# A change to a kernel

A Trainium2 kernel in raw Bass. Each change is traced through the code before it is run; then its result is given, and at the end why.

## The inputs

The reference program's inputs, by name, type and shape:

~~~text
x: float32 [64, 128, 256]
ctx_512: float32 [64, 128, 128]
fside_BxSxS_0: float32 [64, 128, 128]
L0_xattn_a_ln1_g: float32 [256]
L0_xattn_a_ln1_b: float32 [256]
L0_xattn_a_ln2_g: float32 [128]
L0_xattn_a_ln2_b: float32 [128]
L0_xattn_a_Wq: float32 [256, 256]
L0_xattn_a_bq: float32 [256]
L0_xattn_a_Wk: float32 [128, 256]
L0_xattn_a_bk: float32 [256]
L0_xattn_a_Wv: float32 [128, 256]
L0_xattn_a_bv: float32 [256]
L0_xattn_a_Wo: float32 [256, 256]
L0_xattn_a_bo: float32 [256]
L0_xattn_v_ln1_g: float32 [256]
L0_xattn_v_ln1_b: float32 [256]
L0_xattn_v_ln2_g: float32 [128]
L0_xattn_v_ln2_b: float32 [128]
L0_xattn_v_Wq: float32 [256, 256]
L0_xattn_v_bq: float32 [256]
L0_xattn_v_Wk: float32 [128, 256]
L0_xattn_v_bk: float32 [256]
L0_xattn_v_Wv: float32 [128, 256]
L0_xattn_v_bv: float32 [256]
L0_xattn_v_Wo: float32 [256, 256]
L0_xattn_v_bo: float32 [256]
L0_xattn_ln_g: float32 [256]
L0_xattn_ln_b: float32 [256]
L0_xattn_fc_W: float32 [256, 256]
L0_xattn_fc_b: float32 [256]
~~~

## The kernel

This version passes the check below.

~~~python
import concourse.bass as bass
from concourse import mybir
from contextlib import ExitStack
FP32 = mybir.dt.float32
F32R = mybir.dt.float32r
ALU = mybir.AluOpType
ACT = mybir.ActivationFunctionType
AX = mybir.AxisListType
EPS = 1e-5
P = 128
RING = 4
def xattn_kernel(nc, x, ctx_in, fside, w_q, w_kv, w_o, fc_w, vector_cols, bias_rows, out):
    B, S, DT = x.shape
    E = w_q.shape[2]
    KT = DT // P
    KE = E // P
    PAIRS = B // 2
    SCALE = float(E) ** -0.5
    NORMS, BIASES = 8, 12
    LN1, LN2, LNF = (0, 3), (2, 5), 6
    BO, BFC = (0, 1), 2
    x_pairs = x.rearrange("(p b) s d -> p s b d", b=2)
    c_pairs = ctx_in.rearrange("(p b) s d -> p s b d", b=2)
    f_pairs = fside.rearrange("(p b) s d -> p s b d", b=2)
    out_pairs = out.rearrange("(p b) s d -> p s b d", b=2)
    es = ExitStack()
    with es:
        def sb(name, shape, dt=FP32):
            return es.enter_context(nc.sbuf_tensor(name, shape, dt))
        def pb(name):
            return es.enter_context(nc.psum_tensor(name, [P, 512], FP32))
        def sem(name):
            return es.enter_context(nc.semaphore(name))
        ident = sb("ident", [P, P])
        mean_dt = sb("mean_dt", [P, P])
        mean_dc = sb("mean_dc", [P, P])
        minus_half = sb("minus_half", [P, 6])
        eps = sb("eps", [P, 6])
        one = sb("one", [P, 6])
        cols = sb("cols", [P, 2 * NORMS + BIASES])
        shift_less_gain = sb("shift_less_gain", [P, NORMS])
        bias_cols = cols[:, 2 * NORMS:2 * NORMS + BIASES].rearrange("p (a i) -> p a i", a=2)
        rows = sb("rows", [1, 3, E])
        wq = sb("wq", [P, 2, KT, E])
        wkv = sb("wkv", [P, 2, 2, E])
        wo = sb("wo", [P, 2, KE, DT])
        wf = sb("wf", [P, KT, DT])
        gained_q = sb("gained_q", [P, 2, KT, E])
        gained_kv = sb("gained_kv", [P, 2, 2, E])
        row_sum = sb("row_sum", [P, 2, 6])
        added_row = sb("added_row", [P, 2, 6])
        scaled_f = sb("scaled_f", [P, KT, DT])
        f2 = sb("f2", [P, KT, DT])
        q2T = sb("q2T", [P, 2, KE, DT])
        k2T = sb("k2T", [P, 2, KE, P])
        v2T = sb("v2T", [P, 2, KE, P])
        m_hi = sb("m_hi", [P, 2, KT, P], F32R)
        m_lo = sb("m_lo", [P, 2, KT, P], F32R)
        o_hi = sb("o_hi", [P, 2, DT], F32R)
        o_lo = sb("o_lo", [P, 2, DT], F32R)
        f_hi = sb("f_hi", [P, KT, DT], F32R)
        f_lo = sb("f_lo", [P, KT, DT], F32R)
        x_all = sb("x_all", [P, PAIRS, 2, DT])
        raw = sb("raw", [P, RING, 2, 2, P])
        cn = sb("cn", [P, RING, 2, 2, P])
        y = sb("y", [P, RING, 2, DT])
        in_bn = sb("in_bn", [P, 2, 6, 6])
        in_mv = sb("in_mv", [P, 2, 6, 2])
        in_var_eps = sb("in_var_eps", [P, 2, 6])
        in_rstd = sb("in_rstd", [P, 2, 6])
        in_mean_rstd = sb("in_mean_rstd", [P, 2, 6])
        in_offset = sb("in_offset", [P, 2, 6])
        y_bn = sb("y_bn", [P, 2, 2, 6])
        y_mv = sb("y_mv", [P, 2, 2, 2])
        y_var_eps = sb("y_var_eps", [P, 2, 2])
        y_rstd = sb("y_rstd", [P, 2, 2])
        y_mean_rstd = sb("y_mean_rstd", [P, 2, 2])
        y_offset = sb("y_offset", [P, 2, 2])
        xn = sb("xn", [P, 2, 2, DT])
        xT_hi = [sb(f"xT_hi{s}", [P, KT, 2 * P], F32R) for s in range(2)]
        xT_lo = [sb(f"xT_lo{s}", [P, KT, 2 * P], F32R) for s in range(2)]
        cT = sb("cT", [P, 2, 2, 2, P])
        uT = sb("uT", [P, 2, 2, 2, P])
        neg_max = sb("neg_max", [P, 2, 4])
        exps = sb("exps", [P, 2, 4, P])
        exp_sum = sb("exp_sum", [P, 2, 4])
        inv_sum = sb("inv_sum", [P, 2, 4])
        attn = sb("attn", [P, 2, 4, P])
        attnT = sb("attnT", [P, 2, 4, P])
        acT_hi = [sb(f"acT_hi{s}", [P, 4, P], F32R) for s in range(2)]
        acT_lo = [sb(f"acT_lo{s}", [P, 4, P], F32R) for s in range(2)]
        yn = sb("yn", [P, 2, 2, DT])
        yT_hi = [sb(f"yT_hi{s}", [P, KT, 2, P], F32R) for s in range(2)]
        yT_lo = [sb(f"yT_lo{s}", [P, KT, 2, P], F32R) for s in range(2)]
        result = sb("result", [P, 2, 2, DT])
        bank_xT, bank_cT, bank_s, bank_pT = pb("bank_xT"), pb("bank_cT"), pb("bank_s"), pb("bank_pT")
        bank_ac, bank_u, bank_y, bank_f = pb("bank_ac"), pb("bank_u"), pb("bank_y"), pb("bank_f")
        ident_made, consts_made, half_made = sem("ident_made"), sem("consts_made"), sem("half_made")
        cols_in, rows_in = sem("cols_in"), sem("rows_in")
        wq_in, wkv_in, wo_in, wf_in = sem("wq_in"), sem("wkv_in"), sem("wo_in"), sem("wf_in")
        diff_made, q_gained, kv_gained = sem("diff_made"), sem("q_gained"), sem("kv_gained")
        sums_made, sums_biased, rows_made = sem("sums_made"), sem("sums_biased"), sem("rows_made")
        q_turned, k_turned, v_turned = sem("q_turned"), sem("k_turned"), sem("v_turned")
        q2T_made, k2T_made, v2T_made = sem("q2T_made"), sem("k2T_made"), sem("v2T_made")
        f_scaled, f_means_made, f_folded = sem("f_scaled"), sem("f_means_made"), sem("f_folded")
        m_made, o_made = sem("m_made"), sem("o_made")
        hi_made, lo_made = sem("hi_made"), sem("lo_made")
        loaded = [sem(f"loaded{s}") for s in range(RING)]
        stored = [sem(f"stored{s}") for s in range(2)]
        in_bn_done, in_mv_done = sem("in_bn_done"), sem("in_mv_done")
        in_var_done, in_rstd_done = sem("in_var_done"), sem("in_rstd_done")
        in_prod_done, in_norm_ready = sem("in_prod_done"), sem("in_norm_ready")
        y_bn_done, y_mv_done = sem("y_bn_done"), sem("y_mv_done")
        y_var_done, y_rstd_done = sem("y_var_done"), sem("y_rstd_done")
        y_prod_done, y_norm_ready = sem("y_prod_done"), sem("y_norm_ready")
        xn_ready, cn_ready, yn_ready = sem("xn_ready"), sem("cn_ready"), sem("yn_ready")
        xT_done, cT_done, s_done, pT_done = sem("xT_done"), sem("cT_done"), sem("s_done"), sem("pT_done")
        ac_done, u_done, y_done, yT_done, f_done = (sem(n) for n in (
            "ac_done", "u_done", "y_done", "yT_done", "f_done"))
        xhi_ready, xlo_ready, cT_ready, uT_ready = (sem(n) for n in (
            "xhi_ready", "xlo_ready", "cT_ready", "uT_ready"))
        max_ready, exp_ready, inv_ready, attn_ready = (sem(n) for n in (
            "max_ready", "exp_ready", "inv_ready", "attn_ready"))
        attnT_ready, achi_ready, aclo_ready = sem("attnT_ready"), sem("achi_ready"), sem("aclo_ready")
        y_ready, yhi_ready, ylo_ready, out_ready = (sem(n) for n in (
            "y_ready", "yhi_ready", "ylo_ready", "out_ready"))
        def is_pair(p):
            return not isinstance(p, int) or 0 <= p < PAIRS
        def wait_pairs(eng, semaphore, count):
            if not isinstance(count, int) or count > 0:
                eng.wait_ge(semaphore, count)
        def run_periods(eng, period, behind, ahead, skip=0, before={}):
            first = behind + skip
            rounds = (PAIRS - ahead - first) // RING
            after = first + rounds * RING
            for t in range(-ahead, first):
                before.get(t, lambda: None)()
                period(t, t)
            with eng.Fori(first, after - RING + 1, RING) as base:
                for j in range(RING):
                    period(base + j, first + j)
            for t in range(after, PAIRS + behind):
                period(t, t)
        q_banks, bank_k, bank_v, bank_sums = (bank_xT, bank_pT), bank_cT, bank_s, bank_ac
        bank_m, bank_o, bank_fm = bank_u, bank_y, bank_f
        block = es.enter_context(nc.Block())
        @block.sync
        def _(sp):
            sp.dma_start(cols[:, :], vector_cols).then_inc(cols_in, 16)
            def load(p, s):
                wait_pairs(sp, cn_ready, p - RING + 1)
                arrived = loaded[s % RING]
                sp.dma_start(x_all[:, bass.ds(p, 1), :, :], x_pairs[bass.ds(p, 1)].rearrange("p s b d -> s p b d")).then_inc(arrived, 16)
                sp.dma_start(raw[:, s % RING, 0, :, :], c_pairs[bass.ds(p, 1)].rearrange("p s b d -> s (p b) d")).then_inc(arrived, 16)
                sp.dma_start(raw[:, s % RING, 1, :, :], f_pairs[bass.ds(p, 1)].rearrange("p s b d -> s (p b) d")).then_inc(arrived, 16)
            def period(t, s):
                if is_pair(t - 4):
                    sp.wait_ge(out_ready, t - 4 + 1)
                    sp.dma_start(out_pairs[bass.ds(t - 4, 1)].rearrange("p s b d -> s (p b) d"),
                                 result[:, s % 2, :, :]).then_inc(stored[s % 2], 16)
                if is_pair(t + 5):
                    load(t + 5, s + 5)
            def load_wq_wkv():
                sp.dma_start(wq[:, :, :, :], w_q.rearrange("a (k p) e -> p a k e", p=P)).then_inc(wq_in, 16)
                sp.dma_start(wkv[:, :, :, :], w_kv.rearrange("a i p e -> p a i e")).then_inc(wkv_in, 16)
            def load_wo():
                sp.dma_start(rows[:, :, :], bias_rows).then_inc(rows_in, 16)
                sp.dma_start(wo[:, :, :, :], w_o.rearrange("a (k p) d -> p a k d", p=P)).then_inc(wo_in, 16)
            def load_wf():
                sp.dma_start(wf[:, :, :], fc_w.rearrange("(k p) d -> p k d", p=P)).then_inc(wf_in, 16)
            run_periods(sp, period, 4, 5, before={-4: load_wq_wkv, -3: load_wo, -2: load_wf})
            for s in range(2):
                sp.wait_ge(stored[s], 16 * (PAIRS // 2))
        @block.gpsimd
        def _(pool):
            pool.memset(ident[:, :], 0.0).then_inc(ident_made, 1)
            pool.memset(eps[:, :], EPS)
            pool.memset(one[:, :], 1.0)
            pool.memset(minus_half[:, :], -0.5).then_inc(half_made, 1)
            pool.wait_ge(ident_made, 1)
            pool.affine_select(out=ident[:, :], in_=ident[:, :], compare_op=ALU.not_equal, fill=1.0,
                               base=0, pattern=[[-1, P]], channel_multiplier=1).then_inc(ident_made, 1)
            def norm_scalars(p, mv, mv_done, var_eps, var_done, rstd, rstd_done, prod, prod_done, offset, ready):
                pool.wait_ge(mv_done, p + 1)
                rows = var_eps.shape[1]
                pool.tensor_tensor(var_eps, mv[:, :, 1], eps[:, 0:rows], ALU.add).then_inc(var_done, 1)
                pool.wait_ge(var_done, p + 1)
                pool.tensor_tensor(rstd, var_eps, minus_half[:, 0:rows], ALU.pow).then_inc(rstd_done, 1)
                pool.wait_ge(rstd_done, p + 1)
                pool.tensor_tensor(prod, mv[:, :, 0], rstd, ALU.mult).then_inc(prod_done, 1)
                pool.wait_ge(prod_done, p + 1)
                pool.tensor_tensor(offset, one[:, 0:rows], prod, ALU.subtract).then_inc(ready, 1)
            pool.wait_ge(half_made, 1)
            def period(t, s):
                if is_pair(t + 2):
                    p, w = t + 2, s % 2
                    wait_pairs(pool, xn_ready, p - 1)
                    norm_scalars(p, in_mv[:, w], in_mv_done, in_var_eps[:, w], in_var_done, in_rstd[:, w],
                                 in_rstd_done, in_mean_rstd[:, w], in_prod_done, in_offset[:, w], in_norm_ready)
                    pool.wait_ge(in_norm_ready, p + 1)
                    wait_pairs(pool, ac_done, p - 3)
                if is_pair(t - 2):
                    w = s % 2
                    norm_scalars(t - 2, y_mv[:, w], y_mv_done, y_var_eps[:, w], y_var_done, y_rstd[:, w],
                                 y_rstd_done, y_mean_rstd[:, w], y_prod_done, y_offset[:, w], y_norm_ready)
                if is_pair(t + 2):
                    w, r = s % 2, (s + 2) % RING
                    for a in range(2):
                        for b in range(2):
                            i = 2 + 2 * a + b
                            last = pool.tensor_scalar(cn[:, r, a, b, :], raw[:, r, a, b, :], in_rstd[:, w, i:i + 1],
                                                      in_offset[:, w, i:i + 1], ALU.mult, ALU.add)
                    last.then_inc(cn_ready, 1)
                if is_pair(t):
                    w = s % 2
                    pool.wait_ge(inv_ready, t + 1)
                    wait_pairs(pool, pT_done, t - 1)
                    pool.tensor_tensor(attn[:, w], exps[:, w], inv_sum[:, w].unsqueeze(2).to_broadcast([P, 4, P]),
                                       ALU.mult).then_inc(attn_ready, 1)
            run_periods(pool, period, 2, 2)
        @block.scalar
        def _(act):
            def make_q2T():
                act.wait_ge(rows_made, 2)
                for a in range(2):
                    act.wait_ge(q_turned, a + 1)
                    for e in range(KE):
                        act.activation(q2T[:, a, e, :], q_banks[a][:, e * DT:(e + 1) * DT], ACT.Identity,
                                       bias=added_row[:, a, e:e + 1]).then_inc(q2T_made, 1)
            def make_m_hi():
                act.wait_ge(m_made, 1)
                act.activation(flat(m_hi), bank_m[:, :], ACT.Copy, scale=SCALE).then_inc(hi_made, 1)
            def make_v2T():
                act.wait_ge(v_turned, 1)
                for a in range(2):
                    for e in range(KE):
                        at = (a * KE + e) * P
                        act.activation(v2T[:, a, e, :], bank_v[:, at:at + P], ACT.Identity,
                                       bias=added_row[:, a, 4 + e:5 + e]).then_inc(v2T_made, 1)
            def make_o_f_hi():
                act.wait_ge(o_made, 1)
                act.activation(flat(o_hi), bank_o[:, :], ACT.Copy).then_inc(hi_made, 1)
                act.wait_ge(f_folded, 1)
                act.activation(flat(f_hi), flat(f2), ACT.Copy).then_inc(hi_made, 1)
            make_q2T()
            def period(t, s):
                w, v = s % 2, (s + 1) % 2
                if is_pair(t - 3):
                    act.wait_ge(yT_done, t - 3 + 1)
                    act.activation(flat(yT_hi[v]), bank_ac[:, :], ACT.Copy).then_inc(yhi_ready, 1)
                if is_pair(t + 1):
                    act.wait_ge(xT_done, t + 1 + 1)
                    wait_pairs(act, u_done, t + 1 - 1)
                    act.activation(flat(xT_hi[v]), bank_xT[:, :], ACT.Copy).then_inc(xhi_ready, 1)
                if is_pair(t - 1):
                    act.wait_ge(pT_done, t - 1 + 1)
                    wait_pairs(act, ac_done, t - 1 - 1)
                    act.activation(flat(attnT[:, v]), bank_pT[:, :], ACT.Copy).then_inc(attnT_ready, 1)
                if is_pair(t + 1):
                    act.wait_ge(cT_done, t + 1 + 1)
                    wait_pairs(act, s_done, t + 1 - 1)
                    act.activation(flat(cT[:, v]), bank_cT[:, :], ACT.Copy).then_inc(cT_ready, 1)
                if is_pair(t + 2):
                    act.wait_ge(in_norm_ready, t + 2 + 1)
                    wait_pairs(act, xT_done, t + 2 - 1)
                    for b in range(2):
                        last = act.activation(xn[:, w, b, :], x_all[:, bass.ds(t + 2, 1), b, :], ACT.Identity,
                                              bias=in_offset[:, w, b:b + 1], scale=in_rstd[:, w, b:b + 1])
                    last.then_inc(xn_ready, 1)
                if is_pair(t - 1):
                    act.wait_ge(ac_done, t - 1 + 1)
                    wait_pairs(act, y_done, t - 1 - 1)
                    act.activation(flat(acT_hi[v]), bank_ac[:, :], ACT.Copy).then_inc(achi_ready, 1)
                if is_pair(t):
                    act.wait_ge(max_ready, t + 1)
                    wait_pairs(act, attn_ready, t - 1)
                    for i in range(4):
                        last = act.activation(exps[:, w, i, :], bank_s[:, i * P:(i + 1) * P], ACT.Exp,
                                              bias=neg_max[:, w, i:i + 1], accum_out=exp_sum[:, w, i:i + 1])
                    last.then_inc(exp_ready, 1)
                if is_pair(t + 1):
                    act.wait_ge(u_done, t + 1 + 1)
                    wait_pairs(act, s_done, t + 1 - 1)
                    act.activation(flat(uT[:, v]), bank_u[:, :], ACT.Copy).then_inc(uT_ready, 1)
                if is_pair(t - 2):
                    act.wait_ge(y_norm_ready, t - 2 + 1)
                    for b in range(2):
                        last = act.activation(yn[:, w, b, :], y[:, (s - 2) % RING, b, :], ACT.Identity,
                                              bias=y_offset[:, w, b:b + 1], scale=y_rstd[:, w, b:b + 1])
                    last.then_inc(yn_ready, 1)
            run_periods(act, period, 3, 2, before={-1: make_m_hi, 0: make_v2T, 1: make_o_f_hi})
        @block.vector
        def _(dve):
            dve.memset(mean_dt[:, :], 1.0 / DT)
            dve.memset(mean_dc[:, :], 1.0 / P).then_inc(consts_made, 1)
            dve.wait_ge(cols_in, 16)
            dve.tensor_tensor(shift_less_gain[:, :], cols[:, NORMS:2 * NORMS], cols[:, 0:NORMS],
                              ALU.subtract).then_inc(diff_made, 1)
            def make_m_operands():
                dve.wait_ge(wq_in, 16)
                for a in range(2):
                    for k in range(KT):
                        last = dve.tensor_scalar(gained_q[:, a, k, :], wq[:, a, k, :],
                                                 cols[:, LN1[a] + k:LN1[a] + k + 1], None, ALU.mult)
                    last.then_inc(q_gained, 1)
                dve.wait_ge(wkv_in, 16)
                for a in range(2):
                    last = dve.tensor_scalar(gained_kv[:, a], wkv[:, a], cols[:, LN2[a]:LN2[a] + 1], None, ALU.mult)
                last.then_inc(kv_gained, 1)
                dve.wait_ge(sums_made, 1)
                dve.tensor_tensor(row_sum[:, :, :], bank_sums[:, 0:BIASES].rearrange("p (a i) -> p a i", a=2), bias_cols,
                                  ALU.add).then_inc(sums_biased, 1)
                dve.wait_ge(sums_biased, 1)
                dve.tensor_scalar(added_row[:, :, 0:KE], row_sum[:, :, 0:KE], 1.0 / DT, None,
                                  ALU.mult).then_inc(rows_made, 1)
                dve.tensor_scalar(added_row[:, :, KE:6], row_sum[:, :, KE:6], 1.0 / P, None,
                                  ALU.mult).then_inc(rows_made, 1)
                dve.wait_ge(rows_made, 2)
                dve.wait_ge(k_turned, 1)
                for a in range(2):
                    for e in range(KE):
                        at = (a * KE + e) * P
                        last = dve.tensor_scalar(k2T[:, a, e, :], bank_k[:, at:at + P],
                                                 added_row[:, a, KE + e:KE + e + 1], None, ALU.add)
                last.then_inc(k2T_made, 1)
            def make_m_lo():
                dve.wait_ge(hi_made, 1)
                dve.scalar_tensor_tensor(flat(m_lo), bank_m[:, :], SCALE, flat(m_hi).bitcast(FP32),
                                         ALU.mult, ALU.subtract).then_inc(lo_made, 1)
            def make_o_f_lo():
                dve.wait_ge(wf_in, 16)
                for k in range(KT):
                    last = dve.tensor_scalar(scaled_f[:, k, :], wf[:, k, :],
                                             shift_less_gain[:, LNF + k:LNF + k + 1], None, ALU.mult)
                last.then_inc(f_scaled, 1)
                dve.wait_ge(f_means_made, 1)
                for k in range(KT):
                    last = dve.scalar_tensor_tensor(f2[:, k, :], wf[:, k, :], cols[:, LNF + k:LNF + k + 1],
                                                    bank_fm[:, 0:DT], ALU.mult, ALU.add)
                last.then_inc(f_folded, 1)
                dve.wait_ge(hi_made, 2)
                dve.tensor_tensor(flat(o_lo), bank_o[:, :], flat(o_hi).bitcast(FP32), ALU.subtract).then_inc(lo_made, 1)
                dve.wait_ge(hi_made, 3)
                dve.tensor_tensor(flat(f_lo), flat(f2), flat(f_hi).bitcast(FP32), ALU.subtract).then_inc(lo_made, 1)
            def period(t, s):
                w, v, r = s % 2, (s + 1) % 2, s % RING
                if is_pair(t - 2):
                    dve.wait_ge(y_bn_done, t - 2 + 1)
                    wait_pairs(dve, y_norm_ready, t - 2 - 1)
                if is_pair(t - 4):
                    p = t - 4
                    dve.wait_ge(f_done, p + 1)
                    wait_pairs(dve, stored[w], 8 * (p - w))
                    dve.tensor_tensor(flat(result[:, w]), bank_f[:, :], flat(y[:, r]), ALU.add).then_inc(out_ready, 1)
                if is_pair(t - 2):
                    for b in range(2):
                        last = dve.bn_aggr(y_mv[:, w, b, :], y_bn[:, w, b, :])
                    last.then_inc(y_mv_done, 1)
                if is_pair(t - 3):
                    dve.wait_ge(yhi_ready, t - 3 + 1)
                    dve.tensor_tensor(flat(yT_lo[v]), bank_ac[:, :], flat(yT_hi[v]).bitcast(FP32),
                                      ALU.subtract).then_inc(ylo_ready, 1)
                if is_pair(t + 1):
                    dve.wait_ge(xhi_ready, t + 1 + 1)
                    dve.tensor_tensor(flat(xT_lo[v]), bank_xT[:, :], flat(xT_hi[v]).bitcast(FP32),
                                      ALU.subtract).then_inc(xlo_ready, 1)
                if is_pair(t):
                    dve.wait_ge(s_done, t + 1)
                    wait_pairs(dve, exp_ready, t - 1)
                    dve.tensor_reduce(neg_max[:, w], bank_s[:, :].rearrange("p (i k) -> p i k", i=4), AX.X, ALU.max,
                                      negate=True).then_inc(max_ready, 1)
                if is_pair(t + 3):
                    dve.wait_ge(loaded[(s + 3) % RING], 12 * (t + 3 - (s + 3) % RING) + 48)
                    for b in range(2):
                        dve.bn_stats(in_bn[:, v, b, :], x_all[:, bass.ds(t + 3, 1), b, :])
                if is_pair(t - 1):
                    dve.wait_ge(achi_ready, t - 1 + 1)
                    dve.tensor_tensor(flat(acT_lo[v]), bank_ac[:, :], flat(acT_hi[v]).bitcast(FP32),
                                      ALU.subtract).then_inc(aclo_ready, 1)
                if is_pair(t + 3):
                    for i in range(4):
                        last = dve.bn_stats(in_bn[:, v, 2 + i, :], raw[:, (s + 3) % RING, i // 2, i % 2, :])
                    last.then_inc(in_bn_done, 1)
                    wait_pairs(dve, in_norm_ready, t + 3 - 1)
                    dve.wait_ge(in_bn_done, t + 3 + 1)
                if is_pair(t):
                    dve.wait_ge(exp_ready, t + 1)
                    wait_pairs(dve, attn_ready, t - 1)
                    dve.reciprocal(inv_sum[:, w], exp_sum[:, w]).then_inc(inv_ready, 1)
                if is_pair(t + 3):
                    for i in range(6):
                        last = dve.bn_aggr(in_mv[:, v, i, :], in_bn[:, v, i, :])
                    last.then_inc(in_mv_done, 1)
                if is_pair(t - 1):
                    p = t - 1
                    dve.wait_ge(y_done, p + 1)
                    dve.tensor_tensor(y[:, (s - 1) % RING], bank_y[:, :].rearrange("p (b d) -> p b d", b=2),
                                      x_all[:, bass.ds(p, 1), :, :].rearrange("p o b d -> p (o b) d"),
                                      ALU.add).then_inc(y_ready, 1)
                    dve.wait_ge(y_ready, p + 1)
                    for b in range(2):
                        last = dve.bn_stats(y_bn[:, v, b, :], y[:, (s - 1) % RING, b, :])
                    last.then_inc(y_bn_done, 1)
            run_periods(dve, period, 4, 3, skip=2, before={-2: make_m_operands, -1: make_m_lo, 1: make_o_f_lo})
        @block.tensor
        def _(pe):
            pe.wait_ge(diff_made, 1)
            pe.wait_ge(wq_in, 16)
            for a in range(2):
                for e in range(KE):
                    for k in range(KT):
                        pe.matmul(bank_sums[:, 6 * a + e:6 * a + e + 1], wq[:, a, k, e * P:(e + 1) * P],
                                  shift_less_gain[:, LN1[a] + k:LN1[a] + k + 1], start=(k == 0), stop=(k == KT - 1))
            pe.wait_ge(ident_made, 2)
            for a in range(2):
                pe.wait_ge(q_gained, a + 1)
                for e in range(KE):
                    for k in range(KT):
                        at = (e * KT + k) * P
                        last = pe.transpose(q_banks[a][:, at:at + P], gained_q[:, a, k, e * P:(e + 1) * P], ident[:, :])
                last.then_inc(q_turned, 1)
            pe.wait_ge(wkv_in, 16)
            for a in range(2):
                for i in range(2):
                    for e in range(KE):
                        at = 6 * a + KE * (1 + i) + e
                        last = pe.matmul(bank_sums[:, at:at + 1], wkv[:, a, i, e * P:(e + 1) * P],
                                         shift_less_gain[:, LN2[a]:LN2[a] + 1], start=True, stop=True)
            last.then_inc(sums_made, 1)
            pe.wait_ge(kv_gained, 1)
            for i, (bank, done) in enumerate(((bank_k, k_turned), (bank_v, v_turned))):
                for a in range(2):
                    for e in range(KE):
                        at = (a * KE + e) * P
                        last = pe.transpose(bank[:, at:at + P], gained_kv[:, a, i, e * P:(e + 1) * P], ident[:, :])
                last.then_inc(done, 1)
            pe.wait_ge(k2T_made, 1)
            for a in range(2):
                pe.wait_ge(q2T_made, KE * (a + 1))
                for k in range(KT):
                    at = (a * KT + k) * P
                    for e in range(KE):
                        last = pe.matmul(bank_m[:, at:at + P], q2T[:, a, e, k * P:(k + 1) * P], k2T[:, a, e, :],
                                         start=(e == 0), stop=(e == KE - 1))
            last.then_inc(m_made, 1)
            def make_f_and_o():
                pe.wait_ge(consts_made, 1)
                pe.wait_ge(rows_in, 16)
                pe.wait_ge(f_scaled, 1)
                for k in range(KT):
                    pe.matmul(bank_fm[:, 0:DT], mean_dt[:, :], scaled_f[:, k, :], start=(k == 0), stop=False)
                pe.matmul(bank_fm[:, 0:DT], mean_dt[0:1, :], rows[0:1, BFC, :], start=False,
                          stop=True).then_inc(f_means_made, 1)
                pe.wait_ge(wo_in, 16)
                pe.wait_ge(v2T_made, 2 * KE)
                for a in range(2):
                    o = bank_o[:, a * DT:(a + 1) * DT]
                    for e in range(KE):
                        pe.matmul(o, v2T[:, a, e, :], wo[:, a, e, :], start=(e == 0), stop=False)
                    last = pe.matmul(o, mean_dc[0:1, :], rows[0:1, BO[a], :], start=False, stop=True)
                last.then_inc(o_made, 1)
            def period(t, s):
                w, v = s % 2, (s + 1) % 2
                if is_pair(t + 1):
                    p = t + 1
                    pe.wait_ge(xn_ready, p + 1)
                    wait_pairs(pe, xlo_ready, p)
                    for k in range(KT):
                        for b in range(2):
                            at = (2 * k + b) * P
                            last = pe.transpose(bank_xT[:, at:at + P], xn[:, v, b, k * P:(k + 1) * P], ident[:, :])
                    last.then_inc(xT_done, 1)
                if is_pair(t - 1):
                    pe.wait_ge(attn_ready, t - 1 + 1)
                    wait_pairs(pe, attnT_ready, t - 1)
                    for i in range(4):
                        last = pe.transpose(bank_pT[:, i * P:(i + 1) * P], attn[:, v, i, :], ident[:, :])
                    last.then_inc(pT_done, 1)
                if is_pair(t + 1):
                    p, r = t + 1, (s + 1) % RING
                    pe.wait_ge(cn_ready, p + 1)
                    wait_pairs(pe, cT_ready, p)
                    for a in range(2):
                        for b in range(2):
                            at = (2 * a + b) * P
                            last = pe.transpose(bank_cT[:, at:at + P], cn[:, r, a, b, :], ident[:, :])
                    last.then_inc(cT_done, 1)
                if is_pair(t):
                    pe.wait_ge(cT_ready, t + 1)
                    pe.wait_ge(uT_ready, t + 1)
                    if isinstance(t, int) and t == 0:
                        pe.wait_ge(v2T_made, 2 * KE)
                    wait_pairs(pe, exp_ready, t)
                    for a in range(2):
                        for b in range(2):
                            at = (2 * a + b) * P
                            last = pe.matmul(bank_s[:, at:at + P], uT[:, w, a, b, :], cT[:, w, a, b, :],
                                             start=True, stop=True)
                    last.then_inc(s_done, 1)
                if is_pair(t - 1):
                    pe.wait_ge(attnT_ready, t - 1 + 1)
                    wait_pairs(pe, ylo_ready, t - 2)
                    for i in range(4):
                        last = pe.matmul(bank_ac[:, i * P:(i + 1) * P], cn[:, (s - 1) % RING, i // 2, i % 2, :],
                                         attnT[:, v, i, :], start=True, stop=True)
                    last.then_inc(ac_done, 1)
                if isinstance(t, int) and t == -1:
                    pe.wait_ge(lo_made, 1)
                if is_pair(t + 1):
                    pe.wait_ge(xhi_ready, t + 1 + 1)
                    wait_pairs(pe, uT_ready, t + 1)
                    for a in range(2):
                        u = bank_u[:, a * 2 * P:(a + 1) * 2 * P]
                        for k in range(KT):
                            pe.matmul(u, m_hi[:, a, k, :], xT_hi[v][:, k, :], start=(k == 0), stop=False)
                            pe.matmul(u, m_lo[:, a, k, :], xT_hi[v][:, k, :], start=False, stop=False)
                        if a == 0:
                            pe.wait_ge(xlo_ready, t + 1 + 1)
                        for k in range(KT):
                            last = pe.matmul(u, m_hi[:, a, k, :], xT_lo[v][:, k, :], start=False, stop=(k == KT - 1))
                    last.then_inc(u_done, 1)
                if isinstance(t, int) and t == 1:
                    pe.wait_ge(lo_made, 3)
                if is_pair(t - 1):
                    pe.wait_ge(achi_ready, t - 1 + 1)
                    wait_pairs(pe, y_ready, t - 1)
                    for b in range(2):
                        o = bank_y[:, b * DT:(b + 1) * DT]
                        for a in range(2):
                            pe.matmul(o, acT_hi[v][:, 2 * a + b, :], o_hi[:, a, :], start=(a == 0), stop=False)
                            pe.matmul(o, acT_hi[v][:, 2 * a + b, :], o_lo[:, a, :], start=False, stop=False)
                        if b == 0:
                            pe.wait_ge(aclo_ready, t - 1 + 1)
                        for a in range(2):
                            last = pe.matmul(o, acT_lo[v][:, 2 * a + b, :], o_hi[:, a, :], start=False, stop=(a == 1))
                    last.then_inc(y_done, 1)
                if is_pair(t - 3):
                    pe.wait_ge(ylo_ready, t - 3 + 1)
                    wait_pairs(pe, out_ready, t - 3)
                    for b in range(2):
                        o = bank_f[:, b * DT:(b + 1) * DT]
                        for k in range(KT):
                            pe.matmul(o, yT_hi[v][:, k, b, :], f_hi[:, k, :], start=(k == 0), stop=False)
                            pe.matmul(o, yT_hi[v][:, k, b, :], f_lo[:, k, :], start=False, stop=False)
                            last = pe.matmul(o, yT_lo[v][:, k, b, :], f_hi[:, k, :], start=False, stop=(k == KT - 1))
                    last.then_inc(f_done, 1)
                if is_pair(t - 2):
                    pe.wait_ge(yn_ready, t - 2 + 1)
                    wait_pairs(pe, aclo_ready, min(t, PAIRS) if isinstance(t, int) else t)
                    for k in range(KT):
                        for b in range(2):
                            at = (2 * k + b) * P
                            last = pe.transpose(bank_ac[:, at:at + P], yn[:, w, b, k * P:(k + 1) * P], ident[:, :])
                    last.then_inc(yT_done, 1)
            run_periods(pe, period, 3, 1, skip=1, before={1: make_f_and_o})
def flat(ap):
    ap = ap[:]
    names = " ".join("abcdef"[:len(ap.shape) - 1])
    return ap.rearrange(f"p {names} -> p ({names})") if len(ap.shape) > 2 else ap
def kernel(**inputs):
    import numpy as _np
    import concourse.bacc as _bacc
    from concourse import mybir as _mybir
    from concourse.bass_utils import run_bass_kernel_spmd as _run
    given = {n.removeprefix("L0_xattn_"): _np.asarray(a) for n, a in inputs.items()}
    norms = ("a_ln1", "a_ln2", "v_ln1", "v_ln2", "ln")
    vectors = [given[f"{n}_{k}"].reshape(-1, 128) for k in "gb" for n in norms]
    vectors += [given[f"{a}_{b}"].reshape(-1, 128) for a in "av" for b in ("bq", "bk", "bv")]
    laid = {
        "x": given["x"], "ctx": given["ctx_512"], "fside": given["fside_BxSxS_0"],
        "Wq": _np.stack([given[f"{a}_Wq"] for a in "av"]),
        "Wkv": _np.stack([_np.stack([given[f"{a}_Wk"], given[f"{a}_Wv"]]) for a in "av"]),
        "Wo": _np.stack([given[f"{a}_Wo"] for a in "av"]),
        "fc_W": given["fc_W"],
        "vector_cols": _np.concatenate(vectors, axis=0).T,
        "bias_rows": _np.stack([given["a_bo"], given["v_bo"], given["fc_b"]])[None],
    }
    nc = _bacc.Bacc("TRN2", target_bir_lowering=False, num_devices=1)
    arrays, args = {}, []
    for name, a in laid.items():
        a = _np.ascontiguousarray(a)
        arrays[f"in_{name}"] = a
        args.append(nc.dram_tensor(f"in_{name}", a.shape, _mybir.dt.from_np(a.dtype), kind="ExternalInput").ap())
    shape = laid["x"].shape
    args.append(nc.dram_tensor("out_0", shape, _mybir.dt.from_np(laid["x"].dtype), kind="ExternalOutput").ap())
    xattn_kernel(nc, *args)
    r = _run(nc, [arrays], core_ids=[0])
    return r.results[0]["out_0"]
~~~

## The check

Each version is built for the chip and then run in the instruction-level simulator with its race detector on. The run must end, and the outputs must be finite and agree with the reference within bounds. A version can fail by a data race, a semaphore race, a deadlock, NaN or inf, wrong values, a read of memory that it has not written, or a refusal by the build. The simulator fills memory that was never written with NaN and refuses most reads of bytes that still belong to an earlier tile.

## Change 1, to the kernel above

~~~diff
--- before.py
+++ after.py
@@ -8,6 +8,7 @@
 AX = mybir.AxisListType
 EPS = 1e-5
 P = 128
+WARM_UP = 24
 RING = 4
 def xattn_kernel(nc, x, ctx_in, fside, w_q, w_kv, w_o, fc_w, vector_cols, bias_rows, out):
     B, S, DT = x.shape
@@ -39,7 +40,7 @@
         one = sb("one", [P, 6])
         cols = sb("cols", [P, 2 * NORMS + BIASES])
         shift_less_gain = sb("shift_less_gain", [P, NORMS])
-        bias_cols = cols[:, 2 * NORMS:2 * NORMS + BIASES].rearrange("p (a i) -> p a i", a=2)
+        bias_cols = cols[:, 2 * NORMS:2 * NORMS + BIASES]
         rows = sb("rows", [1, 3, E])
         wq = sb("wq", [P, 2, KT, E])
         wkv = sb("wkv", [P, 2, 2, E])
@@ -47,8 +48,8 @@
         wf = sb("wf", [P, KT, DT])
         gained_q = sb("gained_q", [P, 2, KT, E])
         gained_kv = sb("gained_kv", [P, 2, 2, E])
-        row_sum = sb("row_sum", [P, 2, 6])
-        added_row = sb("added_row", [P, 2, 6])
+        row_sum = sb("row_sum", [P, BIASES])
+        added_row = sb("added_row", [P, BIASES])
         scaled_f = sb("scaled_f", [P, KT, DT])
         f2 = sb("f2", [P, KT, DT])
         q2T = sb("q2T", [P, 2, KE, DT])
@@ -141,12 +142,17 @@
                     period(base + j, first + j)
             for t in range(after, PAIRS + behind):
                 period(t, t)
-        q_banks, bank_k, bank_v, bank_sums = (bank_xT, bank_pT), bank_cT, bank_s, bank_ac
+        q_banks, bank_k, bank_v, bank_sums = (bank_xT, bank_pT), bank_cT, bank_s, (bank_ac, bank_y)
         bank_m, bank_o, bank_fm = bank_u, bank_y, bank_f
+        QK = 4 * KE
+        def row_at(i, a, e):
+            return (2 * i + a) * KE + e
         block = es.enter_context(nc.Block())
         @block.sync
         def _(sp):
             sp.dma_start(cols[:, :], vector_cols).then_inc(cols_in, 16)
+            sp.dma_start(wq[:, :, :, :], w_q.rearrange("a (k p) e -> p a k e", p=P)).then_inc(wq_in, 16)
+            sp.dma_start(wkv[:, :, :, :], w_kv.rearrange("a i p e -> p a i e")).then_inc(wkv_in, 16)
             def load(p, s):
                 wait_pairs(sp, cn_ready, p - RING + 1)
                 arrived = loaded[s % RING]
@@ -160,15 +166,12 @@
                                  result[:, s % 2, :, :]).then_inc(stored[s % 2], 16)
                 if is_pair(t + 5):
                     load(t + 5, s + 5)
-            def load_wq_wkv():
-                sp.dma_start(wq[:, :, :, :], w_q.rearrange("a (k p) e -> p a k e", p=P)).then_inc(wq_in, 16)
-                sp.dma_start(wkv[:, :, :, :], w_kv.rearrange("a i p e -> p a i e")).then_inc(wkv_in, 16)
             def load_wo():
-                sp.dma_start(rows[:, :, :], bias_rows).then_inc(rows_in, 16)
                 sp.dma_start(wo[:, :, :, :], w_o.rearrange("a (k p) d -> p a k d", p=P)).then_inc(wo_in, 16)
             def load_wf():
+                sp.dma_start(rows[:, :, :], bias_rows).then_inc(rows_in, 16)
                 sp.dma_start(wf[:, :, :], fc_w.rearrange("(k p) d -> p k d", p=P)).then_inc(wf_in, 16)
-            run_periods(sp, period, 4, 5, before={-4: load_wq_wkv, -3: load_wo, -2: load_wf})
+            run_periods(sp, period, 4, 5, before={-3: load_wf, -2: load_wo})
             for s in range(2):
                 sp.wait_ge(stored[s], 16 * (PAIRS // 2))
         @block.gpsimd
@@ -221,27 +224,31 @@
         @block.scalar
         def _(act):
             def make_q2T():
-                act.wait_ge(rows_made, 2)
+                act.wait_ge(rows_made, 1)
                 for a in range(2):
                     act.wait_ge(q_turned, a + 1)
                     for e in range(KE):
                         act.activation(q2T[:, a, e, :], q_banks[a][:, e * DT:(e + 1) * DT], ACT.Identity,
-                                       bias=added_row[:, a, e:e + 1]).then_inc(q2T_made, 1)
-            def make_m_hi():
-                act.wait_ge(m_made, 1)
-                act.activation(flat(m_hi), bank_m[:, :], ACT.Copy, scale=SCALE).then_inc(hi_made, 1)
+                                       bias=added_row[:, row_at(0, a, e):row_at(0, a, e) + 1]).then_inc(q2T_made, 1)
             def make_v2T():
+                act.wait_ge(rows_made, 3)
                 act.wait_ge(v_turned, 1)
                 for a in range(2):
                     for e in range(KE):
                         at = (a * KE + e) * P
                         act.activation(v2T[:, a, e, :], bank_v[:, at:at + P], ACT.Identity,
-                                       bias=added_row[:, a, 4 + e:5 + e]).then_inc(v2T_made, 1)
+                                       bias=added_row[:, row_at(2, a, e):row_at(2, a, e) + 1]).then_inc(v2T_made, 1)
+            def make_m_hi():
+                act.wait_ge(m_made, 1)
+                act.activation(flat(m_hi), bank_m[:, :], ACT.Copy, scale=SCALE).then_inc(hi_made, 1)
             def make_o_f_hi():
                 act.wait_ge(o_made, 1)
                 act.activation(flat(o_hi), bank_o[:, :], ACT.Copy).then_inc(hi_made, 1)
                 act.wait_ge(f_folded, 1)
                 act.activation(flat(f_hi), flat(f2), ACT.Copy).then_inc(hi_made, 1)
+            def make_v2T_m_hi():
+                make_v2T()
+                make_m_hi()
             make_q2T()
             def period(t, s):
                 w, v = s % 2, (s + 1) % 2
@@ -288,7 +295,7 @@
                         last = act.activation(yn[:, w, b, :], y[:, (s - 2) % RING, b, :], ACT.Identity,
                                               bias=y_offset[:, w, b:b + 1], scale=y_rstd[:, w, b:b + 1])
                     last.then_inc(yn_ready, 1)
-            run_periods(act, period, 3, 2, before={-1: make_m_hi, 0: make_v2T, 1: make_o_f_hi})
+            run_periods(act, period, 3, 2, before={-1: make_v2T_m_hi, 1: make_o_f_hi})
         @block.vector
         def _(dve):
             dve.memset(mean_dt[:, :], 1.0 / DT)
@@ -296,48 +303,50 @@
             dve.wait_ge(cols_in, 16)
             dve.tensor_tensor(shift_less_gain[:, :], cols[:, NORMS:2 * NORMS], cols[:, 0:NORMS],
                               ALU.subtract).then_inc(diff_made, 1)
-            def make_m_operands():
-                dve.wait_ge(wq_in, 16)
-                for a in range(2):
-                    for k in range(KT):
-                        last = dve.tensor_scalar(gained_q[:, a, k, :], wq[:, a, k, :],
-                                                 cols[:, LN1[a] + k:LN1[a] + k + 1], None, ALU.mult)
-                    last.then_inc(q_gained, 1)
-                dve.wait_ge(wkv_in, 16)
-                for a in range(2):
-                    last = dve.tensor_scalar(gained_kv[:, a], wkv[:, a], cols[:, LN2[a]:LN2[a] + 1], None, ALU.mult)
-                last.then_inc(kv_gained, 1)
-                dve.wait_ge(sums_made, 1)
-                dve.tensor_tensor(row_sum[:, :, :], bank_sums[:, 0:BIASES].rearrange("p (a i) -> p a i", a=2), bias_cols,
-                                  ALU.add).then_inc(sums_biased, 1)
-                dve.wait_ge(sums_biased, 1)
-                dve.tensor_scalar(added_row[:, :, 0:KE], row_sum[:, :, 0:KE], 1.0 / DT, None,
-                                  ALU.mult).then_inc(rows_made, 1)
-                dve.tensor_scalar(added_row[:, :, KE:6], row_sum[:, :, KE:6], 1.0 / P, None,
-                                  ALU.mult).then_inc(rows_made, 1)
-                dve.wait_ge(rows_made, 2)
+            def added_rows(n, cs, parts):
+                dve.wait_ge(sums_made, n)
+                dve.tensor_tensor(row_sum[:, cs], bank_sums[n - 1][:, cs], bias_cols[:, cs], ALU.add).then_inc(sums_biased, 1)
+                dve.wait_ge(sums_biased, n)
+                for lo, hi, width in parts:
+                    last = dve.tensor_scalar(added_row[:, lo:hi], row_sum[:, lo:hi], 1.0 / width, None, ALU.mult)
+                last.then_inc(rows_made, 1)
+            dve.wait_ge(wq_in, 16)
+            for a in range(2):
+                for k in range(KT):
+                    last = dve.tensor_scalar(gained_q[:, a, k, :], wq[:, a, k, :],
+                                             cols[:, LN1[a] + k:LN1[a] + k + 1], None, ALU.mult)
+                last.then_inc(q_gained, 1)
+            dve.wait_ge(wkv_in, 16)
+            for a in range(2):
+                last = dve.tensor_scalar(gained_kv[:, a], wkv[:, a], cols[:, LN2[a]:LN2[a] + 1], None, ALU.mult)
+            last.then_inc(kv_gained, 1)
+            def make_k2T():
+                added_rows(1, slice(0, QK), ((0, QK // 2, DT), (QK // 2, QK, P)))
+                dve.wait_ge(rows_made, 1)
                 dve.wait_ge(k_turned, 1)
                 for a in range(2):
                     for e in range(KE):
                         at = (a * KE + e) * P
                         last = dve.tensor_scalar(k2T[:, a, e, :], bank_k[:, at:at + P],
-                                                 added_row[:, a, KE + e:KE + e + 1], None, ALU.add)
+                                                 added_row[:, row_at(1, a, e):row_at(1, a, e) + 1], None, ALU.add)
                 last.then_inc(k2T_made, 1)
-            def make_m_lo():
-                dve.wait_ge(hi_made, 1)
-                dve.scalar_tensor_tensor(flat(m_lo), bank_m[:, :], SCALE, flat(m_hi).bitcast(FP32),
-                                         ALU.mult, ALU.subtract).then_inc(lo_made, 1)
-            def make_o_f_lo():
+                added_rows(2, slice(QK, BIASES), ((QK, BIASES, P),))
+            def scale_f_make_m_lo():
                 dve.wait_ge(wf_in, 16)
                 for k in range(KT):
                     last = dve.tensor_scalar(scaled_f[:, k, :], wf[:, k, :],
                                              shift_less_gain[:, LNF + k:LNF + k + 1], None, ALU.mult)
                 last.then_inc(f_scaled, 1)
+                dve.wait_ge(hi_made, 1)
+                dve.scalar_tensor_tensor(flat(m_lo), bank_m[:, :], SCALE, flat(m_hi).bitcast(FP32),
+                                         ALU.mult, ALU.subtract).then_inc(lo_made, 1)
+            def fold_f():
                 dve.wait_ge(f_means_made, 1)
                 for k in range(KT):
                     last = dve.scalar_tensor_tensor(f2[:, k, :], wf[:, k, :], cols[:, LNF + k:LNF + k + 1],
                                                     bank_fm[:, 0:DT], ALU.mult, ALU.add)
                 last.then_inc(f_folded, 1)
+            def make_o_f_lo():
                 dve.wait_ge(hi_made, 2)
                 dve.tensor_tensor(flat(o_lo), bank_o[:, :], flat(o_hi).bitcast(FP32), ALU.subtract).then_inc(lo_made, 1)
                 dve.wait_ge(hi_made, 3)
@@ -401,17 +410,20 @@
                     for b in range(2):
                         last = dve.bn_stats(y_bn[:, v, b, :], y[:, (s - 1) % RING, b, :])
                     last.then_inc(y_bn_done, 1)
-            run_periods(dve, period, 4, 3, skip=2, before={-2: make_m_operands, -1: make_m_lo, 1: make_o_f_lo})
+            run_periods(dve, period, 4, 3, skip=2, before={-2: make_k2T, -1: scale_f_make_m_lo, 0: fold_f, 1: make_o_f_lo})
         @block.tensor
         def _(pe):
+            pe.wait_ge(ident_made, 2)
+            for _ in range(WARM_UP):
+                pe.transpose(bank_f[:, 0:P], ident[:, :], ident[:, :])
             pe.wait_ge(diff_made, 1)
             pe.wait_ge(wq_in, 16)
             for a in range(2):
                 for e in range(KE):
+                    at = row_at(0, a, e)
                     for k in range(KT):
-                        pe.matmul(bank_sums[:, 6 * a + e:6 * a + e + 1], wq[:, a, k, e * P:(e + 1) * P],
+                        pe.matmul(bank_sums[0][:, at:at + 1], wq[:, a, k, e * P:(e + 1) * P],
                                   shift_less_gain[:, LN1[a] + k:LN1[a] + k + 1], start=(k == 0), stop=(k == KT - 1))
-            pe.wait_ge(ident_made, 2)
             for a in range(2):
                 pe.wait_ge(q_gained, a + 1)
                 for e in range(KE):
@@ -420,15 +432,14 @@
                         last = pe.transpose(q_banks[a][:, at:at + P], gained_q[:, a, k, e * P:(e + 1) * P], ident[:, :])
                 last.then_inc(q_turned, 1)
             pe.wait_ge(wkv_in, 16)
-            for a in range(2):
-                for i in range(2):
-                    for e in range(KE):
-                        at = 6 * a + KE * (1 + i) + e
-                        last = pe.matmul(bank_sums[:, at:at + 1], wkv[:, a, i, e * P:(e + 1) * P],
-                                         shift_less_gain[:, LN2[a]:LN2[a] + 1], start=True, stop=True)
-            last.then_inc(sums_made, 1)
             pe.wait_ge(kv_gained, 1)
             for i, (bank, done) in enumerate(((bank_k, k_turned), (bank_v, v_turned))):
+                for a in range(2):
+                    for e in range(KE):
+                        at = row_at(1 + i, a, e)
+                        last = pe.matmul(bank_sums[i][:, at:at + 1], wkv[:, a, i, e * P:(e + 1) * P],
+                                         shift_less_gain[:, LN2[a]:LN2[a] + 1], start=True, stop=True)
+                last.then_inc(sums_made, 1)
                 for a in range(2):
                     for e in range(KE):
                         at = (a * KE + e) * P
@@ -443,7 +454,7 @@
                         last = pe.matmul(bank_m[:, at:at + P], q2T[:, a, e, k * P:(k + 1) * P], k2T[:, a, e, :],
                                          start=(e == 0), stop=(e == KE - 1))
             last.then_inc(m_made, 1)
-            def make_f_and_o():
+            def make_f_means():
                 pe.wait_ge(consts_made, 1)
                 pe.wait_ge(rows_in, 16)
                 pe.wait_ge(f_scaled, 1)
@@ -451,6 +462,7 @@
                     pe.matmul(bank_fm[:, 0:DT], mean_dt[:, :], scaled_f[:, k, :], start=(k == 0), stop=False)
                 pe.matmul(bank_fm[:, 0:DT], mean_dt[0:1, :], rows[0:1, BFC, :], start=False,
                           stop=True).then_inc(f_means_made, 1)
+            def make_o():
                 pe.wait_ge(wo_in, 16)
                 pe.wait_ge(v2T_made, 2 * KE)
                 for a in range(2):
@@ -476,6 +488,8 @@
                     for i in range(4):
                         last = pe.transpose(bank_pT[:, i * P:(i + 1) * P], attn[:, v, i, :], ident[:, :])
                     last.then_inc(pT_done, 1)
+                if isinstance(t, int) and t == -1:
+                    make_f_means()
                 if is_pair(t + 1):
                     p, r = t + 1, (s + 1) % RING
                     pe.wait_ge(cn_ready, p + 1)
@@ -552,7 +566,7 @@
                             at = (2 * k + b) * P
                             last = pe.transpose(bank_ac[:, at:at + P], yn[:, w, b, k * P:(k + 1) * P], ident[:, :])
                     last.then_inc(yT_done, 1)
-            run_periods(pe, period, 3, 1, skip=1, before={1: make_f_and_o})
+            run_periods(pe, period, 3, 1, skip=1, before={0: make_o})
 def flat(ap):
     ap = ap[:]
     names = " ".join("abcdef"[:len(ap.shape) - 1])
@@ -565,7 +579,7 @@
     given = {n.removeprefix("L0_xattn_"): _np.asarray(a) for n, a in inputs.items()}
     norms = ("a_ln1", "a_ln2", "v_ln1", "v_ln2", "ln")
     vectors = [given[f"{n}_{k}"].reshape(-1, 128) for k in "gb" for n in norms]
-    vectors += [given[f"{a}_{b}"].reshape(-1, 128) for a in "av" for b in ("bq", "bk", "bv")]
+    vectors += [given[f"{a}_{b}"].reshape(-1, 128) for b in ("bq", "bk", "bv") for a in "av"]
     laid = {
         "x": given["x"], "ctx": given["ctx_512"], "fside": given["fside_BxSxS_0"],
         "Wq": _np.stack([given[f"{a}_Wq"] for a in "av"]),
~~~

### Trace

1. The diff, in order.
- `WARM_UP = 24` is a new constant.
- `bias_cols`, `row_sum` and `added_row` become flat, 12 columns each.
- `bank_sums` becomes the pair (bank_ac, bank_y). `QK = 4 * KE` and `row_at` are new.
- SP: the wq and wkv loads move ahead of all periods. The rows load joins wf (before period -3), and wo loads before -2.
- ACT: `make_q2T` waits `rows_made` 1. `make_v2T` gains a wait of `rows_made` 3 and moves before period -1, ahead of `make_m_hi`.
- DVE: gained_q/gained_kv come before all periods. `added_rows` is called twice in `make_k2T`. f scaling moves to -1 and `fold_f` to 0.
- PE: 24 warm-up transposes go into bank_f, the sums are split over two banks with two `sums_made` increments, `make_f_means` runs inside period -1, and `make_o` before 0.
- Host: the order of the bias vectors changes.

2. Shapes. The full-bank operations on m (2 by KT by 128 = 512 columns) give KT = 2 and DT = 256. BIASES = 12 over 2 by 3 by KE gives KE = 2. So `QK` = 8. `row_at(0,a,e)` covers 0..3, `row_at(1,..)` 4..7, `row_at(2,..)` 8..11. The host now lists bq a, bq v, bk a, bk v, bv a, bv v, two columns each, which is columns 0..11 in the same order. The factors are 1/DT on 0:4, 1/P on 4:8 and 1/P on 8:12, which fits q with DT and k, v with P. Indices and values agree.

3. Do the warm-up transposes read an unfinished identity or disturb a bank? `pe.wait_ge(ident_made, 2)` now stands before them, and the second increment comes from `affine_select`. They are fp32, SBUF to PSUM, bank_f columns 0..127. The next bank_f writer is `make_f_means` on PE, with start at k == 0. The Trainium skill's PSUM page says MATMULs complete in program order, so the overwrite is ordered. DVE reads bank_fm only after `f_means_made`. Closed.

4. Sums in two banks. PE writes bank_ac columns 0..3 in groups of two matmuls, each group finished before the next start, then columns 4..7 with start=True, and the last one increments `sums_made` to 1. DVE waits 1 and reads bank_ac 0:8. PE meanwhile writes bank_cT, then bank_y 8..11, giving `sums_made` 2, then bank_s. DVE waits 2 and reads bank_y 8:12. No bank is shared while it is read: bank_ac is next written in period 1 by `t - 1`, and bank_y by `make_o`, which waits `v2T_made` 4. The start bit clears flags but not data, so finished columns survive. Both increments come from PE in order.

5. Operand availability. gained_q waits `wq_in` 16, gained_kv waits `wkv_in` 16. SP issues both loads without a preceding wait, so neither can be held up by a period. The PE sum matmuls keep `diff_made` and `wq_in`, and the kv sums keep `wkv_in`. scaled_f waits `wf_in`, loaded before SP period -3. rows is covered by `rows_in`. `fold_f` reads wf and cols, both already waited for. These close.

6. `rows_made`, increments against waits. The writer is:
`for lo, hi, width in parts: last = dve.tensor_scalar(...)` and then, outside the loop, `last.then_inc(rows_made, 1)`.
Call 1, `added_rows(1, slice(0, QK), ((0, 4), (4, 8)))` in effect, has two tensor_scalar instructions and one increment: the value is 1. Call 2, on 8:12, has one instruction and one increment: the value is 2. The two old increments per `make_m_operands` are removed. No other line increments `rows_made`.
Waits: DVE `dve.wait_ge(rows_made, 1)` passes after call 1. ACT `make_q2T` waits 1 and passes. ACT `make_v2T` has `act.wait_ge(rows_made, 3)`. The highest value the semaphore ever reaches is 2.

7. Could `make_k2T` run more than once? `before={-2: make_k2T, ...}` is consulted only in the first loop of `run_periods`, once per t. DVE has ahead = 3, so t = -3, -2, ... and the call at -2 happens once. The total stays 2, and the wait for 3 has nothing to meet it.

8. Is that wait reached, and what stops? ACT finishes `make_q2T` once `rows_made` 1 and q_turned 2 have arrived. Its period -2 needs `in_norm_ready` 1. DVE period -3 makes the statistics of pair 0 from `loaded[0]` at 48, and Pool turns them into the scalars, so ACT writes xn and `xn_ready` reaches 1. Then before period -1 ACT enters `make_v2T_m_hi`, where `make_v2T` blocks at `rows_made` 3 with the value at 2.
`make_m_hi` never runs, so `hi_made` stays 0. DVE at -1 scales f, then blocks at `hi_made` 1. PE at -1 transposes xn, runs `make_f_means`, and later needs `lo_made` 1, which DVE never gives. SP ends up waiting on `out_ready`. No engine can leave this state, whatever the schedule.

9. Does anything fail before the block? ACT reading added_row 0:4 while DVE writes 8:12 touches disjoint columns, likewise row_sum. PE's xn transposes overwrite bank_xT only after `q2T_made` 4, waited before m. cT transposes overwrite bank_cT after `k2T_made`. bank_fm and bank_y are separate banks. The slice arguments give plain 2-D column ranges, PSUM is read by DVE with one PSUM input, and SBUF totals do not grow. No earlier race or refusal appears.

10. Weighing. The relayout, split banks and moved loads hold up. The one fault is certain on every schedule: a wait for 3 on a semaphore whose two increments end it at 2. The forecast is that ACT stops before its period -1, DVE and PE follow, and the run never ends.

Verdict before the run: it deadlocks (chance of passing: 2 in 100).

### Result

The version deadlocked.

~~~text
DeadlockException: Deadlock detected!
simulate(): machine quiescent with 22 timeline(s) still parked — deadlock:
  core 0 I-1784: parked on SemWait { wait: SyncWait { sync_type: semaphore, id: 127, ant_name: Some("lo_made"), wait_mode: sem_ge_imm, wait_value: Some(1), wait_reg: None }, receive_overhead_ns: 12 }
  core 0 I-292: parked on SemWait { wait: SyncWait { sync_type: semaphore, id: 135, ant_name: Some("in_mv_done"), wait_mode: sem_ge_imm, wait_value: Some(3), wait_reg: None }, receive_overhead_ns: 35 }
  core 0 I-498: parked on SemWait { wait: SyncWait { sync_type: semaphore, id: 114, ant_name: Some("rows_made"), wait_mode: sem_ge_imm, wait_value: Some(3), wait_reg: None }, receive_overhead_ns: 4 }
  core 0 I-79: parked on SemWait { wait: SyncWait { sync_type: semaphore, id: 147, ant_name: Some("cn_ready"), wait_mode: sem_ge_imm, wait_value: Some(3), wait_reg: None }, receive_overhead_ns: 0 }
[cut]
~~~

## Trying a fix

Steps 6 to 8 of the trace found it: I-498, parked on `rows_made` with wait_value 3, is `make_v2T`, and I-1784 on `lo_made` 1 follows. The repair asks for 2, which covers columns 8:12; a third increment after the second `added_rows` call would mark no further result.

~~~diff
--- before.py
+++ after.py
@@ -232,5 +232,5 @@
                                        bias=added_row[:, row_at(0, a, e):row_at(0, a, e) + 1]).then_inc(q2T_made, 1)
             def make_v2T():
-                act.wait_ge(rows_made, 3)
+                act.wait_ge(rows_made, 2)
                 act.wait_ge(v_turned, 1)
                 for a in range(2):
~~~

The second `added_rows` call brings `rows_made` to 2 after writing columns 8:12, so `make_v2T` reads finished biases. It needs only `sums_made` 2, which PE gives before its wait for `k2T_made`, so no cycle remains. Then `make_m_hi` and `lo_made` 1 follow in order, and after them `make_o` and `fold_f`. The remaining risk is a fault in those late setup stages that the deadlock hid; their bank handovers are all covered by waits, and no space total changes. Chance of passing: 94 in 100.

The patched version passed the check.

The pass confirms that `rows_made` 2 is reachable and enough: the simulator ran to the end with its race detector on and correct outputs, though the patched version was not run on a chip. The patch cures the fault. It gives up no overlap and no part of the change, and no other wait needed mending. The moved loads, the warm-up transposes and the split banks passed together; no run tested one alone.

## Why change 1 failed

The rule is plain counting in the code: a wait above the total of all increments is never met. Before the change, `make_m_operands` gave two increments, `make_q2T` waited for both, and `make_v2T` ran later on the same engine without a wait of its own on `rows_made`. A chip would hang too (not run); the Trainium skill's page on debugging hangs lists unsatisfiable semaphore waits as a usual cause of kernel hangs.

The trace in hindsight. Step 6 decided the case, with step 7 excluding a second run of `make_k2T` and step 8 following the block to DVE and PE.

Step 8 is false in "SP ends up waiting on `out_ready`". SP's first such wait stands in its period 4. It parks earlier, in period 1, where `load` of pair 6 waits for `cn_ready` at 6 - 4 + 1 = 3 while Pool has given only 2.

The failing run left open what lay behind the block. The patched version's pass shows no second fault there, and clears the relayout and the split banks in the simulator only.

To carry over. When a change moves a `then_inc` out of a loop or splits one producer into several calls, total the increments over the whole program and compare that total with every wait on the semaphore, those on other engines included.
